# A change to a kernel

A Trainium2 kernel in Tile for eight cores. Each change is traced through the code before it is run; then its result is given, and at the end why.

## The inputs

From the reference program:

~~~python
kernel_name = 'mk_audio_tower_d1_tok_audfeat768_r4_2f3e78'
~~~

The reference program's inputs, by name, type and shape, before any split over the cores:

~~~text
x: bfloat16 [4, 750, 192]
L0_tok_gamma: bfloat16 [192]
L0_tok_beta: bfloat16 [192]
L0_tok_w: bfloat16 [192]
L0_tok_b: bfloat16 [1]
L0_attn_Wq: bfloat16 [192, 192]
L0_attn_Wk: bfloat16 [192, 192]
L0_attn_Wv: bfloat16 [192, 192]
L0_attn_Wproj: bfloat16 [192, 192]
L0_ffn_Wg: bfloat16 [192, 8]
L0_ffn_W1: bfloat16 [8, 192, 768]
L0_ffn_b1: bfloat16 [8, 768]
L0_ffn_W2: bfloat16 [8, 768, 192]
L0_ffn_b2: bfloat16 [8, 192]
~~~

## The kernel

This version passes the check below.

~~~python
import contextlib
import numpy as np
import ml_dtypes
import concourse.bass as bass
import concourse.tile as tile
from concourse import mybir
F32 = mybir.dt.float32
BF = mybir.dt.bfloat16
F16 = mybir.dt.float16
U32 = mybir.dt.uint32
OP = mybir.AluOpType
ACTF = mybir.ActivationFunctionType
NB, N, D, KEEP = 4, 750, 192, 525
PT, NCH = 125, 6
NH, HD = 12, 16
C = 528
Q = 264
E, DF, NM = 8, 768, 6
DG = D + 16
class Half:
    def __init__(self, name, j0, n, T, chunks):
        self.name, self.j0, self.n, self.T, self.TP, self.chunks = name, j0, n, T, n // T, chunks
HA = Half("A", 0, 128, 1, (0, 1))
HB = Half("B", 128, 136, 2, (2, 3, 4))
def input_shard_spec():
    return {"x": (("core_a", "core_b"), None, None)}
def _consts():
    bf = ml_dtypes.bfloat16
    fold = np.zeros((128, 128), np.float32)
    for k in range(128):
        for m in range(128):
            if k // 32 == m // 32 and k % 16 == m % 16:
                fold[k, m] = 1
    i2 = np.concatenate([np.eye(64), np.eye(64)], 0).astype(np.float32)
    perm = np.zeros((192, 384), np.float32)
    for h in range(NH):
        base = (h // 4) * 128 + (h % 4) * 32
        for d in range(HD):
            perm[h * 16 + d, base + d] = 1
            if d % 2 == 0:
                perm[h * 16 + d + 1, base + 16 + d] = -1
            else:
                perm[h * 16 + d - 1, base + 16 + d] = 1
    permk = np.zeros((128, 768), np.float32)
    permk[:96, :384] = perm[:96]
    permk[:96, 384:] = perm[96:]
    sel = np.zeros((128, 1024), np.float32)
    for e in range(8):
        sel[e, 128 * e:128 * e + 128] = 1
    io8 = np.tile(np.arange(8, dtype=np.float32)[None], (128, 1))
    cb = np.concatenate([permk, fold, i2, sel, io8], 1).astype(bf)
    tab = np.zeros((8, 128, 592), np.float16)
    cs = np.zeros((8, 128, C), np.float32)
    freq = 1.0 / 10000.0 ** (np.arange(8, dtype=np.float32) / 8)
    for pid in range(8):
        h = pid % 2
        pos = np.arange(C) ^ h
        tab[pid, :, :C] = pos
        tab[pid, :, C:] = pos[:128, None] <= (2 * np.arange(64) + h)[None, :]
        ang = pos[None, :].astype(np.float32) * freq[:, None].astype(np.float32)
        for s in range(4):
            for d in range(16):
                cs[pid, 32 * s + d] = np.cos(ang[d // 2])
                cs[pid, 32 * s + 16 + d] = np.sin(ang[d // 2])
    return cb, tab, cs
def weave(*plan):
    for gen, k in plan:
        i = 0
        while k is None or i < k:
            if next(gen, "end") == "end":
                break
            i += 1
def run(gen):
    for _ in gen:
        pass
def kernel(tc, ins, outs):
    nc = tc.nc
    out = outs[0]
    cb_np, tab_np, cs_np = _consts()
    d_cb = nc.inline_tensor(cb_np, name="cst_bf")
    d_tab = nc.inline_tensor(tab_np, name="cst_tab")
    d_cs = nc.inline_tensor(cs_np, name="cst_cs")
    MM = nc.tensor.matmul
    st = contextlib.ExitStack()
    with st:
        con = st.enter_context(tc.sbuf_pool(name="con", bufs=1))
        wk = st.enter_context(tc.sbuf_pool(name="wk", bufs=1))
        ps = st.enter_context(tc.psum_pool(name="ps", bufs=1))
        def sbank(p, name):
            return ps.tile([p, 512], F32, name=name, tag="s", bufs=4)
        def bank(p, name, tag):
            return ps.tile([p, 512], F32, name=name, tag=tag, bufs=1)
        everyA = con.tile([HA.TP, 8, D], BF, name="everyA")
        everyB = con.tile([HB.TP, 2, 8, D], BF, name="everyB")
        xg = con.tile([PT, NCH, DG], BF, name="xg")
        x = xg[:, :, 0:D]
        xsrc = ins["x"][0].rearrange("(c p) d -> p c d", p=PT)
        nc.sync.dma_start(out=x[:, 0:3, :], in_=xsrc[:, 0:3, :])
        nc.scalar.dma_start(out=x[:, 3:6, :], in_=xsrc[:, 3:6, :])
        gcol = con.tile([96, 2, 2], BF, name="gcol")
        nc.sync.dma_start(out=gcol[:, 0, :], in_=ins["L0_tok_gamma"][:].rearrange("(k p) -> p k", p=96))
        nc.sync.dma_start(out=gcol[:, 1, :], in_=ins["L0_tok_w"][:].rearrange("(k p) -> p k", p=96))
        wgn = con.tile([96, 2, 8], BF, name="wgn")
        nc.sync.dma_start(out=wgn[:], in_=ins["L0_ffn_Wg"][:, :].rearrange("(k p) e -> p k e", p=96))
        pid = nc.sync.partition_id()
        cb = con.tile([128, cb_np.shape[1]], BF, name="cb")
        wqkv = {}
        for nm in ("Wk", "Wq", "Wv", "Wproj"):
            wqkv[nm] = con.tile([96, 2, D], BF, name=nm)
        def wload(nm):
            nc.sync.dma_start(out=wqkv[nm][:], in_=ins["L0_attn_" + nm][:, :].rearrange("(k p) d -> p k d", p=96))
        wload("Wk")
        nc.sync.dma_start(out=cb[:], in_=d_cb[:, :])
        tab = con.tile([128, 592], F16, name="tab")
        nc.sync.dma_start(out=tab[:], in_=d_tab[bass.ds(pid, 1), :, :].rearrange("a p f -> (a p) f"))
        wload("Wq")
        wload("Wv")
        cs = con.tile([128, C], F32, name="cs")
        nc.sync.dma_start(out=cs[:], in_=d_cs[bass.ds(pid, 1), :, :].rearrange("a p f -> (a p) f"))
        wload("Wproj")
        b2s = con.tile([8, D], BF, name="b2s")
        nc.sync.dma_start(out=b2s[:], in_=ins["L0_ffn_b2"][:, :])
        w1a = con.tile([128, E, DF], BF, name="w1a")
        w1b = con.tile([65, E, DF], BF, name="w1b")
        w2 = con.tile([128, E, NM, D], BF, name="w2")
        nc.sync.dma_start(out=w1b[64:65, :, :], in_=ins["L0_ffn_b1"][:, :].unsqueeze(0))
        for g in range(4):
            es = slice(2 * g, 2 * g + 2)
            nc.sync.dma_start(out=w1a[:, es, :], in_=ins["L0_ffn_W1"][es, 0:128, :].rearrange("e p f -> p e f"))
            nc.sync.dma_start(out=w1b[0:64, es, :], in_=ins["L0_ffn_W1"][es, 128:192, :].rearrange("e p f -> p e f"))
            for e in (2 * g, 2 * g + 1):
                nc.sync.dma_start(out=w2[:, e, :, :], in_=ins["L0_ffn_W2"][e].rearrange("(m p) d -> p m d", p=128))
        perm = cb[:96, 0:768].rearrange("p (k f) -> p k f", k=2)
        fold = cb[:, 768:896]
        i2 = cb[:, 896:960]
        sel = cb[0:8, 960:1984]
        iota8 = cb[:, 1984:1992]
        iota = tab[:PT, 0:C]
        mask = tab[:, C:C + 64]
        ident = con.tile([128, 128], BF, name="ident")
        nc.gpsimd.memset(ident[:], 0.0)
        nc.gpsimd.affine_select(out=ident[:], in_=ident[:], pattern=[[1, 128]], compare_op=OP.not_equal,
                                fill=1.0, base=0, channel_multiplier=-1)
        warm = con.tile([1, 8], F32, name="warm")
        nc.vector.memset(warm[:], 0.0)
        nc.scalar.activation(out=warm[:], in_=warm[:], func=ACTF.Erf)
        dummy = con.tile([128, 512], BF, name="dummy")
        nc.vector.memset(dummy[:], 0.0)
        onesb = con.tile([128, 128], BF, name="onesb")
        nc.vector.memset(onesb[:], 1.0)
        mones = con.tile([PT, 1], BF, name="mones")
        nc.vector.memset(mones[:], -1.0)
        mhalf = con.tile([128, NCH], F32, name="mhalf")
        nc.vector.memset(mhalf[:], -0.5)
        identf = con.tile([PT, PT], F32, name="identf")
        nc.gpsimd.tensor_copy(out=identf[:], in_=ident[:PT, :PT])
        rbase = con.tile([PT, NCH], F32, name="rbase")
        nc.gpsimd.iota(rbase[:], pattern=[[PT, NCH]], base=0, channel_multiplier=1, allow_small_or_imprecise_dtypes=True)
        vx = con.tile([128, 5, NH, 32], BF, name="vx")
        xn2s = {}
        for H in (HA, HB):
            xn2s[H] = con.tile([H.TP, H.T, 256], BF, name="xn2" + H.name)
        front = tc.manual_schedule(engines={mybir.EngineType.PE, mybir.EngineType.Activation, mybir.EngineType.DVE, mybir.EngineType.Pool})
        front.__enter__()
        pw = bank(128, "pwarm", "z")
        def busy(k):
            for _ in range(k):
                MM(pw[:], lhsT=dummy[:, 0:128], rhs=dummy[:], start=True, stop=True)
        busy(5)
        def heat(p, k, w=512):
            for _ in range(k):
                MM(p[:, 0:w], lhsT=dummy[:, 0:p.shape[0]], rhs=dummy[:, 0:w], start=True, stop=True)
        xt = con.tile([96, 2, N], BF, name="xt")
        gw32 = wk.tile([96, 2], F32, name="gw32")
        gwr = wk.tile([96, 2, 2], BF, name="gwr")
        bst = wk.tile([PT, NCH, 6], F32, name="bst")
        mv = wk.tile([PT, NCH, 2], F32, name="mv")
        for hf in range(2):
            p = [sbank(96, "pxt") for _ in range(2)]
            for c in range(3):
                for io in range(2):
                    MM(p[io][:, PT * c:PT * c + PT], lhsT=x[:, 3 * hf + c, 96 * io:96 * io + 96], rhs=ident[:PT, :PT], start=True, stop=True)
            for io in range(2):
                nc.scalar.copy(out=xt[:, io, 375 * hf:375 * hf + 375], in_=p[io][:, 0:375])
            for c in range(3):
                nc.vector.bn_stats(out=bst[:, 3 * hf + c, :], in_=x[:, 3 * hf + c, :])
            if hf == 0:
                nc.vector.tensor_tensor(out=gw32[:], in0=gcol[:, 0, :], in1=gcol[:, 1, :], op=OP.mult)
                nc.vector.tensor_copy(out=gwr[:, :, 0], in_=gw32[:])
                nc.vector.tensor_tensor(out=gwr[:, :, 1], in0=gw32[:], in1=gwr[:, :, 0], op=OP.subtract)
            busy(2)
        for c in range(NCH):
            nc.vector.bn_aggr(out=mv[:, c, :], in_=bst[:, c, :])
        pd = bank(PT, "pd", "m")
        for c in [NCH] + list(range(NCH)):
            for io in range(2):
                l = xt[:, io, PT * c:PT * c + PT] if c < NCH else onesb[:96, 0:PT]
                MM(pd[:, 2 * c:2 * c + 2], lhsT=l, rhs=gwr[:, io, :], start=(io == 0), stop=(io == 1))
        busy(4)
        ve = wk.tile([PT, NCH], F32, name="ve")
        nc.vector.tensor_scalar(out=ve[:], in0=mv[:, :, 1], scalar1=1e-5, scalar2=None, op0=OP.add)
        rv = wk.tile([PT, NCH], F32, name="rv")
        nc.vector.reciprocal(out=rv[:], in_=ve[:])
        dcp = wk.tile([PT, NCH + 1, 2], F32, name="dcp")
        nc.vector.tensor_copy(out=dcp[:].rearrange("p a b -> p (a b)"), in_=pd[:, 0:14])
        ds = wk.tile([PT, NCH + 1], F32, name="ds")
        nc.vector.tensor_tensor(out=ds[:], in0=dcp[:, :, 0], in1=dcp[:, :, 1], op=OP.add)
        nd = wk.tile([PT, NCH], F32, name="nd")
        nc.vector.scalar_tensor_tensor(out=nd[:], in0=mv[:, :, 0], scalar=ds[:, NCH:NCH + 1], in1=ds[:, 0:NCH], op0=OP.mult, op1=OP.subtract)
        dr = wk.tile([PT, NCH], F32, name="dr")
        nc.vector.scalar_tensor_tensor(out=dr[:], in0=nd[:], scalar=-1.0, in1=rv[:], op0=OP.mult, op1=OP.mult)
        ab = wk.tile([PT, NCH], F32, name="ab")
        nc.vector.scalar_tensor_tensor(out=ab[:], in0=nd[:], scalar=-1.0, in1=nd[:], op0=OP.mult, op1=OP.max)
        key = wk.tile([PT, NCH], F32, name="key")
        nc.vector.tensor_tensor(out=key[:], in0=ab[:], in1=dr[:], op=OP.mult)
        nkey = wk.tile([PT, NCH], F32, name="nkey")
        nc.vector.tensor_scalar(out=nkey[:], in0=key[:], scalar1=-1.0, scalar2=None, op0=OP.mult)
        def split(dst, src):
            nc.vector.tensor_copy(out=dst[:, :, 0:8], in_=src)
            nc.vector.tensor_tensor(out=dst[:, :, 8:16], in0=src, in1=dst[:, :, 0:8], op=OP.subtract)
        pg = bank(96, "pg", "Y")
        for k in range(2):
            MM(pg[:, 0:8], lhsT=onesb[:96, 0:96], rhs=wgn[:, k, :], start=(k == 0), stop=(k == 1))
        wgc = wk.tile([96, 2, 8], F32, name="wgc")
        nc.vector.scalar_tensor_tensor(out=wgc[:], in0=pg[:, 0:8].unsqueeze(1).to_broadcast([96, 2, 8]), scalar=-1.0 / D, in1=wgn[:], op0=OP.mult, op1=OP.add)
        wgh = wk.tile([96, 2, 16], BF, name="wgh")
        split(wgh, wgc[:])
        wpt = con.tile([96, 2, DG], BF, name="wpt")
        rstd = wk.tile([PT, NCH], F32, name="rstd")
        nc.gpsimd.tensor_tensor(out=rstd[:], in0=ve[:], in1=mhalf[:PT, :], op=OP.pow)
        nmr = wk.tile([PT, NCH], F32, name="nmr")
        nc.gpsimd.tensor_tensor(out=nmr[:], in0=mv[:, :, 0], in1=rstd[:], op=OP.mult)
        nc.gpsimd.tensor_scalar(out=nmr[:], in0=nmr[:], scalar1=-1.0, scalar2=None, op0=OP.mult)
        nc.gpsimd.memset(vx[:], 1.0)
        kps = [sbank(PT, "kps") for _ in range(2)]
        kv = [k[:].rearrange("p (c b) -> p c b", b=128)[:, :, 0:PT] for k in kps]
        for c in reversed(range(NCH)):
            MM(kv[c // 4][:, c % 4, :], lhsT=key[:, c:c + 1].to_broadcast([PT, PT]), rhs=identf[:], start=True, stop=True)
        sbc = wk.tile([PT, NCH, PT], F32, name="sbc")
        xn = con.tile([PT, NCH, D], BF, name="xn")
        def norm(c):
            nc.scalar.activation(out=xn[:, c, :], in_=x[:, c, :], func=ACTF.Identity, bias=nmr[:, c:c + 1], scale=rstd[:, c:c + 1])
        norm(0)
        nc.scalar.copy(out=sbc[:, 4:6, :], in_=kv[1][:, 0:2, :])
        norm(1)
        nc.scalar.copy(out=sbc[:, 0:4, :], in_=kv[0])
        G = wk.tile([PT, NCH, NCH, PT], BF, name="G")
        U = wk.tile([PT, NCH, PT], BF, name="U")
        acc = wk.tile([PT, NCH], F32, name="acc")
        for c in reversed(range(NCH)):
            nc.vector.tensor_scalar(out=G[:, c, c:NCH, :], in0=sbc[:, c:NCH, :], scalar1=key[:, c:c + 1], scalar2=0.0,
                                    op0=OP.is_gt, op1=OP.add, accum_out=acc[:, c:c + 1])
        for lo in (3, 0):
            for c in range(lo, lo + 3):
                nc.scalar.activation(out=U[:, c, :], in_=sbc[:, c, :], func=ACTF.Sign, bias=nkey[:, c:c + 1])
            nc.scalar.activation(out=U[:, lo:lo + 3, :], in_=U[:, lo:lo + 3, :], func=ACTF.Square)
            nc.gpsimd.affine_select(out=U[:, lo:lo + 3, :], in_=U[:, lo:lo + 3, :], pattern=[[0, 3], [1, PT]], compare_op=OP.is_gt, fill=0.0, base=0, channel_multiplier=-1)
        for c in range(2, NCH):
            norm(c)
        for H in (HA, HB):
            nc.gpsimd.memset(xn2s[H][:, :, 192:193], 1.0)
            nc.gpsimd.memset(xn2s[H][:, :, 193:256], 0.0)
        def stack_w(nm):
            w = wqkv[nm]
            p = [sbank(96, "pw") for _ in range(2)]
            o = con.tile([96, 2, 384], BF, name="st" + nm)
            for io in range(2):
                for k in range(2):
                    MM(p[io][:, 0:384], lhsT=w[:, k, 96 * io:96 * io + 96], rhs=perm[:, k, :], start=(k == 0), stop=(k == 1))
                nc.scalar.copy(out=o[:, io, :], in_=p[io][:, 0:384])
            return o
        def transpose_w(nm, o, tag):
            p = bank(96, "pt" + nm, tag)
            for io in range(2):
                for k in range(2):
                    MM(p[:, 192 * io + 96 * k:192 * io + 96 * k + 96], lhsT=wqkv[nm][:, k, 96 * io:96 * io + 96], rhs=ident[:96, :96], start=True, stop=True)
            nc.scalar.copy(out=o, in_=p[:, 0:384].rearrange("p (a b) -> p a b", a=2))
        wks = stack_w("Wk")
        wqs = stack_w("Wq")
        wvt = con.tile([96, 2, D], BF, name="wvt")
        transpose_w("Wv", wvt[:], "h")
        transpose_w("Wproj", wpt[:, :, 0:D], "Y")
        pr = bank(PT, "pr", "m")
        for k in range(2):
            for ko in range(2):
                MM(pr[:96, 32 + 16 * k:48 + 16 * k], lhsT=wqkv["Wproj"][:, ko, 96 * k:96 * k + 96], rhs=wgh[:, ko, :], start=(ko == 0), stop=(ko == 1))
        for c in range(NCH):
            for io in range(2):
                MM(pr[:, 128 + 16 * c:144 + 16 * c], lhsT=xt[:, io, PT * c:PT * c + PT], rhs=wgh[:, io, :], start=(io == 0), stop=(io == 1))
        first = True
        for c in reversed(range(NCH)):
            for c2 in range(c + 1, NCH):
                MM(pr[:, c2:c2 + 1], lhsT=G[:, c, c2, :], rhs=mones[:], start=first, stop=False, skip_group_check=True)
                first = False
            if c == 1:
                busy(1)
                for cc_ in (3, 4, 5, 0, 1, 2):
                    MM(pr[:, cc_:cc_ + 1], lhsT=U[:, cc_, :], rhs=mones[:], start=False, stop=False, skip_group_check=True)
            elif c:
                busy(1 if c > 3 else 2 if c == 2 else 1)
        busy(2)
        rb = wk.tile([PT, NCH], F32, name="rb")
        nc.vector.tensor_tensor(out=rb[:], in0=acc[:], in1=rbase[:], op=OP.add)
        rank = wk.tile([PT, NCH], F32, name="rank")
        nc.vector.tensor_tensor(out=rank[:], in0=pr[:, 0:NCH], in1=rb[:], op=OP.add)
        P = con.tile([PT, NCH, C], BF, name="P")
        for lo, hi in ((0, 256), (256, C)):
            for c in range(NCH):
                nc.vector.tensor_scalar(out=P[:, c, lo:hi], in0=iota[:, lo:hi], scalar1=rank[:, c:c + 1], scalar2=None, op0=OP.is_equal)
        front.__exit__(None, None, None)
        xnt = con.tile([96, 2, C], BF, name="xnt")
        kt = con.tile([128, 3, C], BF, name="kt")
        qt = con.tile([128, 3, Q], BF, name="qt")
        def permute(H):
            c0, nc_ = 2 * H.j0, 2 * H.n
            if H is HA:
                p = [sbank(96, "px") for _ in range(2)]
                for c in range(NCH):
                    for io in range(2):
                        MM(p[io][:, 0:nc_], lhsT=xn[:, c, 96 * io:96 * io + 96], rhs=P[:, c, c0:c0 + nc_], start=(c == 0), stop=(c == NCH - 1))
                nc.scalar.copy(out=xnt[:, 0, c0:c0 + nc_], in_=p[0][:, 0:nc_])
                nc.scalar.copy(out=xnt[:, 1, c0:c0 + nc_], in_=p[1][:, 0:nc_])
                heat(bank(128, "heat", "z"), 2)
                return
            p = [bank(96, "px", "m"), bank(96, "px", "h")]
            for io in range(2):
                for c in range(NCH):
                    MM(p[io][:, 0:nc_], lhsT=xn[:, c, 96 * io:96 * io + 96], rhs=P[:, c, c0:c0 + nc_], start=(c == 0), stop=(c == NCH - 1))
                    if c == 2:
                        yield
                nc.scalar.copy(out=xnt[:, io, c0:c0 + nc_], in_=p[io][:, 0:nc_])
                yield
        def qkv(H):
            c0, nc_, n = 2 * H.j0, 2 * H.n, H.n
            p = sbank(128, "pqa")
            for j in range(3):
                for io in range(2):
                    MM(p[:, n * j:n * j + n], lhsT=wqs[:, io, 128 * j:128 * j + 128], rhs=xnt[:, io, c0:c0 + nc_:2], start=(io == 0), stop=(io == 1))
            qa = wk.tile([128, 3, n], BF, name="qa", tag="qa", bufs=2)
            nc.vector.tensor_tensor(out=qa[:], in0=p[:, 0:3 * n].rearrange("p (a b) -> p a b", a=3),
                                    in1=cs[:, c0:c0 + nc_:2].unsqueeze(1).to_broadcast([128, 3, n]), op=OP.mult)
            yield
            for j in range(3):
                p = sbank(128, "pk")
                for io in range(2):
                    MM(p[:, 0:nc_], lhsT=wks[:, io, 128 * j:128 * j + 128], rhs=xnt[:, io, c0:c0 + nc_], start=(io == 0), stop=(io == 1))
                nc.vector.tensor_tensor(out=kt[:, j, c0:c0 + nc_], in0=p[:, 0:nc_], in1=cs[:, c0:c0 + nc_], op=OP.mult)
            yield
            pf = bank(128, "pq", "z")
            MM(pf[:, 0:3 * n], lhsT=fold, rhs=qa[:].rearrange("p a b -> p (a b)"), start=True, stop=True)
            nc.scalar.copy(out=qt[:, :, H.j0:H.j0 + n], in_=pf[:, 0:3 * n].rearrange("p (a b) -> p a b", a=3))
            yield
            pv = bank(128, "pvv", "z")
            for i, c in enumerate(H.chunks[:2]):
                for io in range(2):
                    MM(pv[:, D * i:D * i + D], lhsT=xnt[:, io, 128 * c:128 * c + 128], rhs=wvt[:, io, :], start=(io == 0), stop=(io == 1))
            for i, c in enumerate(H.chunks[:2]):
                nc.scalar.copy(out=vx[:, c, :, 0:16], in_=pv[:, D * i:D * i + D].rearrange("p (h d) -> p h d", h=NH))
            if len(H.chunks) > 2:
                pv = bank(128, "pv4", "z")
                for io in range(2):
                    MM(pv[0:16, 0:D], lhsT=xnt[:, io, 512:528], rhs=wvt[:, io, :], start=(io == 0), stop=(io == 1))
                nc.scalar.copy(out=vx[0:16, 4, :, 0:16], in_=pv[0:16, 0:D].rearrange("p (h d) -> p h d", h=NH))
            yield
        def router_terms():
            wpg = wk.tile([96, 2, 8], F32, name="wpg")
            nc.vector.reduce_sum(out=wpg[:], in_=pr[:96, 32:64].rearrange("p (k s e) -> p k e s", k=2, s=2), axis=mybir.AxisListType.X)
            split(wpt[:, :, D:DG], wpg[:])
            xwg = wk.tile([PT, NCH, 8], F32, name="xwg")
            nc.vector.reduce_sum(out=xwg[:], in_=pr[:, 128:224].rearrange("p (k s e) -> p k e s", k=NCH, s=2), axis=mybir.AxisListType.X)
            split(xg[:, :, D:DG], xwg[:])
        def attention(H, S):
            n = H.n
            last = H.chunks[-1]
            todo = [(c, sp) for c in range(last + 1) for sp in range(2)]
            def geo(c):
                q0 = max(H.j0, 64 * c)
                return q0, H.j0 + n - q0, (128 if c < 4 else 16)
            def weights(c, sp):
                q0, m, nk = geo(c)
                p = [sbank(128, "psc") for _ in range(2)]
                for j in range(3):
                    for s in range(2):
                        r = 32 * (2 * sp + s)
                        MM(p[s][:nk, j * m:j * m + m], lhsT=kt[r:r + 32, j, 128 * c:128 * c + nk], rhs=qt[r:r + 32, j, q0:q0 + m], start=True, stop=True)
                ws = []
                dg = min(64, m) if 64 * c >= H.j0 else 0
                for s in range(2):
                    w32 = wk.tile([128, 3, m], F32, name="w32", tag="w32", bufs=4)
                    nc.scalar.activation(out=w32[:nk].rearrange("p a b -> p (a b)"), in_=p[s][:nk, 0:3 * m], func=ACTF.Erf, scale=0.25)
                    w = wk.tile([128, 3, m], BF, name="w", tag="w", bufs=8)
                    if dg:
                        nc.vector.scalar_tensor_tensor(out=w[:nk, :, 0:dg], in0=w32[:nk, :, 0:dg], scalar=1.0,
                                                       in1=mask[:nk, 0:dg].unsqueeze(1).to_broadcast([nk, 3, dg]), op0=OP.add, op1=OP.mult)
                    if m > dg:
                        nc.vector.tensor_scalar(out=w[:nk, :, dg:m], in0=w32[:nk, :, dg:m], scalar1=1.0, scalar2=None, op0=OP.add)
                    ws.append(w)
                return ws
            def av(c, sp, ws):
                if "Y" not in S:
                    S["Y"] = bank(128, "Y", "Y")
                Y = S["Y"]
                q0, m, nk = geo(c)
                for j in range(3):
                    for s in range(2):
                        sl = 2 * sp + s
                        MM(Y[32 * sl:32 * sl + 32, j * n + q0 - H.j0:j * n + n], lhsT=vx[:nk, c, 4 * j + sl, :], rhs=ws[s][:nk, j, :],
                           start=(c == 0 and j == 0), stop=(c == last), tile_position=(0, 32 * sl), skip_group_check=True)
            held = []
            def score():
                if todo:
                    held.append((*todo[0], weights(*todo[0])))
                    todo.pop(0)
            def mix():
                if held:
                    av(*held.pop(0))
            return score, mix
        def chain_begin(H, S):
            T, TP = H.T, H.TP
            h = bank(TP, "hps", "h")
            S["h"] = h
            for t in range(T):
                for c in range(NCH):
                    a = 2 * (H.j0 + t)
                    MM(h[:, DG * t:DG * t + DG], lhsT=P[:, c, a:a + 2 * T * (TP - 1) + 1:2 * T], rhs=xg[:, c, :],
                       start=(t == 0 and c == 0), stop=False, skip_group_check=True)
        def chain(H, S, heats):
            T, TP, n, nm = H.T, H.TP, H.n, H.name
            Y = S["Y"]
            ysb = wk.tile([128, 3, n], BF, name="ysb" + nm)
            nc.scalar.copy(out=ysb[:].rearrange("p a b -> p (a b)"), in_=Y[:, 0:3 * n])
            yield
            pt = [bank(TP, "pty", "m" if t == 0 else "Y") for t in range(T)]
            heat(pt[0], heats[0])
            for t in range(T):
                for j in range(3):
                    MM(pt[t][:, 128 * j:128 * j + 128], lhsT=ysb[:, j, t::T], rhs=ident[:], start=True, stop=True)
            den = wk.tile([TP, T, NH], F32, name="den" + nm)
            pv = [pt[t][:, 0:384].rearrange("p (h x) -> p h x", x=32) for t in range(T)]
            for t in range(T):
                nc.vector.tensor_scalar(out=den[:, t, :], in0=pv[t][:, :, 16], scalar1=1e-6, scalar2=None, op0=OP.max)
            rec = wk.tile([TP, T, NH], F32, name="rec" + nm)
            nc.vector.reciprocal(out=rec[:], in_=den[:])
            yn = wk.tile([TP, T, D], BF, name="yn" + nm)
            for t in range(T):
                nc.vector.tensor_tensor(out=yn[:, t, :].rearrange("p (h d) -> p h d", h=NH), in0=pv[t][:, :, 0:16],
                                        in1=rec[:, t, :].unsqueeze(2).to_broadcast([TP, NH, 16]), op=OP.mult)
            yield
            p = bank(96, "pyt", "m")
            heat(p, heats[1])
            for k in range(2):
                for t in range(T):
                    o = n * k + TP * t
                    MM(p[:, o:o + TP], lhsT=yn[:, t, 96 * k:96 * k + 96], rhs=ident[:TP, :TP], start=True, stop=True)
            yt = wk.tile([96, 2, n], BF, name="yt" + nm)
            nc.scalar.copy(out=yt[:].rearrange("p a b -> p (a b)"), in_=p[:, 0:2 * n])
            yield
            h = S["h"]
            for t in range(T):
                for k in range(2):
                    MM(h[:, DG * t:DG * t + DG], lhsT=yt[:, k, TP * t:TP * t + TP], rhs=wpt[:, k, :], start=False, stop=(k == 1), skip_group_check=True)
            bs = wk.tile([TP, T, 6], F32, name="bs" + nm)
            mv2 = wk.tile([TP, T, 2], F32, name="mv2" + nm)
            for t in range(T):
                nc.vector.bn_stats(out=bs[:, t, :], in_=h[:, DG * t:DG * t + D])
            for t in range(T):
                nc.vector.bn_aggr(out=mv2[:, t, :], in_=bs[:, t, :])
            ve2 = wk.tile([TP, T], F32, name="ve2" + nm)
            nc.vector.tensor_scalar(out=ve2[:], in0=mv2[:, :, 1], scalar1=1e-5, scalar2=None, op0=OP.add)
            rs2 = wk.tile([TP, T], F32, name="rs2" + nm)
            nc.gpsimd.tensor_tensor(out=rs2[:], in0=ve2[:], in1=mhalf[:TP, 0:T], op=OP.pow)
            hv = h[:, 0:DG * T].rearrange("p (t c) -> p t c", t=T)
            lg = wk.tile([TP, T, 8], F32, name="lg" + nm)
            nc.vector.reduce_sum(out=lg[:], in_=hv[:, :, D:DG].rearrange("p t (s e) -> p t e s", s=2), axis=mybir.AxisListType.X)
            m8 = wk.tile([TP, T, 8], F32, name="m8" + nm)
            ix = wk.tile([TP, T, 8], U32, name="ix" + nm)
            for t in range(T):
                nc.vector.max(out=m8[:, t, :], in_=lg[:, t, :])
            for t in range(T):
                nc.vector.max_index(out=ix[:, t, :], in_max=m8[:, t, :], in_values=lg[:, t, :])
            df = wk.tile([TP, T], F32, name="df" + nm)
            nc.vector.tensor_tensor(out=df[:], in0=m8[:, :, 0], in1=m8[:, :, 1], op=OP.subtract)
            ixf = wk.tile([TP, T, 2], F32, name="ixf" + nm)
            nc.vector.tensor_copy(out=ixf[:], in_=ix[:, :, 0:2])
            dz = wk.tile([TP, T], F32, name="dz" + nm)
            nc.vector.tensor_tensor(out=dz[:], in0=df[:], in1=rs2[:], op=OP.mult)
            sg = wk.tile([TP, 2, T], F32, name="sg" + nm)
            nc.scalar.activation(out=sg[:, 0, :], in_=dz[:], func=ACTF.Sigmoid)
            nc.scalar.activation(out=sg[:, 1, :], in_=dz[:], func=ACTF.Sigmoid, scale=-1.0)
            xn2 = xn2s[H]
            for t in range(T):
                nc.vector.tensor_scalar(out=xn2[:, t, 0:192], in0=h[:, DG * t:DG * t + D], scalar1=mv2[:, t, 0:1], scalar2=rs2[:, t:t + 1], op0=OP.subtract, op1=OP.mult)
            cwa = wk.tile([TP, 2, T, 8], F32, name="cwa" + nm)
            cw = wk.tile([TP, T, 8], BF, name="cw" + nm)
            for t in range(T):
                for i in range(2):
                    nc.vector.tensor_scalar(out=cwa[:, i, t, :], in0=iota8[:TP, :], scalar1=ixf[:, t, i:i + 1], scalar2=sg[:, i, t:t + 1], op0=OP.is_equal, op1=OP.mult)
            nc.vector.tensor_tensor(out=cw[:], in0=cwa[:, 0], in1=cwa[:, 1], op=OP.add)
            hsb = con.tile([TP, T, D], F32, name="hsb" + nm)
            S["hsb"] = hsb
            nc.scalar.copy(out=hsb[:], in_=hv[:, :, 0:D])
            yield
            p = bank(128, "pa", "m")
            heat(p, heats[2])
            for i in range(2):
                for t in range(T):
                    o = n * i + TP * t
                    MM(p[:, o:o + TP], lhsT=xn2[:, t, 128 * i:128 * i + 128], rhs=ident[:TP, :TP], start=True, stop=True)
            xab = con.tile([128, 2, n], BF, name="xab" + nm)
            S["xab"] = xab
            nc.scalar.copy(out=xab[:].rearrange("p a b -> p (a b)"), in_=p[:, 0:2 * n])
            yield
            p = bank(8, "pct", "m")
            heat(p, heats[3])
            for t in range(T):
                MM(p[:, TP * t:TP * t + TP], lhsT=cw[:, t, :], rhs=ident[:TP, :TP], start=True, stop=True)
            cwt = con.tile([8, n], BF, name="cwt" + nm)
            S["cwt"] = cwt
            nc.vector.tensor_copy(out=cwt[:], in_=p[:, 0:n])
            yield
            cbc = con.tile([128, E, n], BF, name="cbc" + nm)
            xe = con.tile([128, E, 2, n], BF, name="xe" + nm)
            S["xe"] = xe
            def weigh(e):
                eng = nc.vector if e % 2 == 0 else nc.gpsimd
                eng.tensor_tensor(out=xe[:, e], in0=xab[:], in1=cbc[:, e, :].unsqueeze(1).to_broadcast([128, 2, n]), op=OP.mult)
            for e0 in (0, 3, 6):
                es = range(e0, min(e0 + 3, E))
                p = bank(128, "pcb", "m")
                for e in es:
                    MM(p[:, n * (e - e0):n * (e - e0 + 1)], lhsT=sel[:, 128 * e:128 * e + 128], rhs=cwt[:], start=True, stop=True)
                nc.scalar.copy(out=cbc[:, e0:e0 + len(es), :].rearrange("p a b -> p (a b)"), in_=p[:, 0:n * len(es)])
                for e in es:
                    weigh(e)
                yield
        def moe(H, S):
            T, TP, n, nm = H.T, H.TP, H.n, H.name
            xe, cwt, hsb = (S[k] for k in ("xe", "cwt", "hsb"))
            z = bank(128, "z", "z")
            hT = {}
            def up(e):
                p = [sbank(128, "hp") for _ in range(2)]
                h = wk.tile([128, NM, n], BF, name="hT", tag="hT", bufs=3)
                for m in range(NM):
                    for k in range(2):
                        for c in range(2):
                            w = (w1a if k == 0 else w1b)[:, e, 128 * m + 64 * c:128 * m + 64 * c + 64]
                            r = xe[:, e, 0, :] if k == 0 else xe[0:65, e, 1, :]
                            MM(p[m // 3][64 * c:64 * c + 64, n * (m % 3):n * (m % 3) + n], lhsT=w, rhs=r, start=(m % 3 == 0 and k == 0), stop=(k == 1),
                               tile_position=(0, 64 * c), skip_group_check=True)
                nc.scalar.activation(out=h[:, 0:3, :].rearrange("p a b -> p (a b)"), in_=p[0][:, 0:3 * n], func=ACTF.Relu)
                nc.vector.tensor_scalar(out=h[:, 3:6, :].rearrange("p a b -> p (a b)"), in0=p[1][:, 0:3 * n], scalar1=0.0, scalar2=None, op0=OP.max)
                hT[e] = h
            def down(e):
                h = hT[e]
                for g in range(0, NM, 2):
                    for m, d in ((g, 0), (g, 1), (g + 1, 0), (g + 1, 1), (g, 2), (g + 1, 2)):
                        o = 64 * (d if d < 2 else m % 2)
                        zz = z[o:o + 64, 0:n] if d < 2 else z[o:o + 64, n:2 * n]
                        MM(zz, lhsT=w2[:, e, m, 64 * d:64 * d + 64], rhs=h[:, m, :], start=(e == 0 and m == 0 and d < 2), stop=False,
                           tile_position=(0, o), skip_group_check=True)
            up(0)
            yield
            for e in range(1, E):
                up(e)
                yield
                down(e - 1)
                yield
            down(E - 1)
            for d in range(3):
                o = 64 * (d % 2)
                zz = z[o:o + 64, 0:n] if d < 2 else z[o:o + 64, n:2 * n]
                MM(zz, lhsT=b2s[:, 64 * d:64 * d + 64], rhs=cwt[:], start=False, stop=True, tile_position=(0, o), skip_group_check=True)
            yield
            zs = wk.tile([128, 2, n], BF, name="zs" + nm)
            nc.scalar.copy(out=zs[:, 0, :], in_=z[:, 0:n])
            nc.vector.tensor_copy(out=zs[:, 1, :], in_=z[:, n:2 * n])
            fin = con.tile([TP, T, D], BF, name="fin" + nm)
            p = bank(TP, "pf", "m")
            for t in range(T):
                MM(p[:, D * t:D * t + 128], lhsT=zs[:, 0, TP * t:TP * t + TP], rhs=ident[:], start=True, stop=True)
                MM(p[:, D * t + 128:D * t + 192], lhsT=zs[:, 1, TP * t:TP * t + TP], rhs=i2, start=True, stop=True)
            nc.vector.tensor_tensor(out=fin[:].rearrange("p a b -> p (a b)"), in0=p[:, 0:D * T], in1=hsb[:].rearrange("p a b -> p (a b)"), op=OP.add)
            S["fin"] = fin
            yield
        with tc.collective(replica_groups=[list(range(8))], shared_outs=[everyA[:], everyB[:]], sems=2) as cc:
            SA, SB = {}, {}
            middle = tc.manual_schedule(engines={mybir.EngineType.PE})
            middle.__enter__()
            run(permute(HA))
            pB, qA, qB = permute(HB), qkv(HA), qkv(HB)
            def go(*gens):
                for g in gens:
                    if callable(g):
                        g()
                    else:
                        next(g, None)
            PA, VA = attention(HA, SA)
            PB, VB = attention(HB, SB)
            cA, cB = chain(HA, SA, (0, 0, 0, 0)), chain(HB, SB, (0, 0, 0, 0))
            mA = moe(HA, SA)
            go(qA, qA, pB, pB, qA, pB, pB, PA, qA, qB, PA, qB, VA, PA, qB, VA, PA, qB, VA, VA)
            go(cA)
            router_terms()
            hz = bank(128, "heatz", "z")
            def hot(k):
                return lambda: heat(hz, k)
            chain_begin(HA, SA)
            go(PB, cA, PB, hot(2), cA, VB, cA, PB, VB, hot(2), PB, VB, hot(1), cA, lambda: chain_begin(HB, SB), cA, hot(1), PB, VB, cA, hot(2), PB, VB, cA, hot(3))
            go(PB, VB, cA, hot(2), mA, PB, VB, mA, PB, VB, mA, VB, mA, VB, cB, mA)
            for _ in range(12):
                go(mA, cB)
            run(cB)
            run(mA)
            inc = cc.remote_dma_broadcast_einops(everyA[:], SA["fin"][:, 0, :], remote_sem=cc.sems[0], repeat="R p f -> S p R f")
            mb = moe(HB, SB)
            for _ in range(6):
                next(mb)
            cc.wait_inc(cc.sems[0], inc, acquire=[everyA[:]])
            nc.sync.dma_start(out=out[:, 0:256, :].rearrange("b (p h) d -> p b (h d)", h=2), in_=everyA[:].rearrange("p (b h) d -> p b (h d)", h=2))
            run(mb)
            inc = 0
            for t in range(2):
                inc += cc.remote_dma_broadcast_einops(everyB[:, t], SB["fin"][:, t, :], remote_sem=cc.sems[1], repeat="R p f -> S p R f")
            middle.__exit__(None, None, None)
            cc.wait_inc(cc.sems[1], inc, acquire=[everyB[:]])
        for t in range(2):
            eng = nc.sync if t == 0 else nc.scalar
            eng.dma_start(out=out[:, 256:524, :].rearrange("b (p t h) d -> t p b (h d)", t=2, h=2)[t], in_=everyB[0:67, t].rearrange("p (b h) d -> p b (h d)", h=2))
        nc.sync.dma_start(out=out[:, 524, :].unsqueeze(0), in_=everyB[67:68, 0, 0:8:2, :])
~~~

## The check

Each version is built for the chip and then run in the instruction-level simulator with its race detector on. The run must end, and the outputs must be finite and agree with the reference within bounds. A version can fail by a data race, a semaphore race, a deadlock, NaN or inf, wrong values, a read of memory that it has not written, or a refusal by the build. The simulator fills memory that was never written with NaN and refuses most reads of bytes that still belong to an earlier tile. Tile gives a tile its slot at its first write; tiles of one tag take their slots in the order in which the code first writes them, while other ready work may be reordered; a deadlock over slots is found when the kernel is built.

## Change 1, to the kernel above

~~~diff
--- before.py
+++ after.py
@@ -350,14 +350,14 @@
             MM(pf[:, 0:3 * n], lhsT=fold, rhs=qa[:].rearrange("p a b -> p (a b)"), start=True, stop=True)
             nc.scalar.copy(out=qt[:, :, H.j0:H.j0 + n], in_=pf[:, 0:3 * n].rearrange("p (a b) -> p a b", a=3))
             yield
-            pv = bank(128, "pvv", "z")
+            pv = bank(128, "pvv", "Y") if H is HA else sbank(128, "pvv")
             for i, c in enumerate(H.chunks[:2]):
                 for io in range(2):
                     MM(pv[:, D * i:D * i + D], lhsT=xnt[:, io, 128 * c:128 * c + 128], rhs=wvt[:, io, :], start=(io == 0), stop=(io == 1))
             for i, c in enumerate(H.chunks[:2]):
                 nc.scalar.copy(out=vx[:, c, :, 0:16], in_=pv[:, D * i:D * i + D].rearrange("p (h d) -> p h d", h=NH))
             if len(H.chunks) > 2:
-                pv = bank(128, "pv4", "z")
+                pv = sbank(128, "pv4")
                 for io in range(2):
                     MM(pv[0:16, 0:D], lhsT=xnt[:, io, 512:528], rhs=wvt[:, io, :], start=(io == 0), stop=(io == 1))
                 nc.scalar.copy(out=vx[0:16, 4, :, 0:16], in_=pv[0:16, 0:D].rearrange("p (h d) -> p h d", h=NH))
@@ -396,24 +396,25 @@
                         nc.vector.tensor_scalar(out=w[:nk, :, dg:m], in0=w32[:nk, :, dg:m], scalar1=1.0, scalar2=None, op0=OP.add)
                     ws.append(w)
                 return ws
-            def av(c, sp, ws):
+            def av(c, ws):
                 if "Y" not in S:
                     S["Y"] = bank(128, "Y", "Y")
                 Y = S["Y"]
                 q0, m, nk = geo(c)
                 for j in range(3):
-                    for s in range(2):
-                        sl = 2 * sp + s
-                        MM(Y[32 * sl:32 * sl + 32, j * n + q0 - H.j0:j * n + n], lhsT=vx[:nk, c, 4 * j + sl, :], rhs=ws[s][:nk, j, :],
+                    for sl in range(4):
+                        MM(Y[32 * sl:32 * sl + 32, j * n + q0 - H.j0:j * n + n], lhsT=vx[:nk, c, 4 * j + sl, :], rhs=ws[sl][:nk, j, :],
                            start=(c == 0 and j == 0), stop=(c == last), tile_position=(0, 32 * sl), skip_group_check=True)
             held = []
             def score():
                 if todo:
-                    held.append((*todo[0], weights(*todo[0])))
-                    todo.pop(0)
+                    c, sp = todo.pop(0)
+                    held.append(weights(c, sp))
+            done = []
             def mix():
-                if held:
-                    av(*held.pop(0))
+                if len(held) >= 2:
+                    av(len(done), held.pop(0) + held.pop(0))
+                    done.append(1)
             return score, mix
         def chain_begin(H, S):
             T, TP = H.T, H.TP
@@ -599,17 +600,16 @@
             PB, VB = attention(HB, SB)
             cA, cB = chain(HA, SA, (0, 0, 0, 0)), chain(HB, SB, (0, 0, 0, 0))
             mA = moe(HA, SA)
-            go(qA, qA, pB, pB, qA, pB, pB, PA, qA, qB, PA, qB, VA, PA, qB, VA, PA, qB, VA, VA)
+            go(qA, qA, pB, pB, qA, pB, pB, PA, qA, qB, PA, qB, VA, PA, PA, qB, VA)
             go(cA)
             router_terms()
             hz = bank(128, "heatz", "z")
             def hot(k):
                 return lambda: heat(hz, k)
             chain_begin(HA, SA)
-            go(PB, cA, PB, hot(2), cA, VB, cA, PB, VB, hot(2), PB, VB, hot(1), cA, lambda: chain_begin(HB, SB), cA, hot(1), PB, VB, cA, hot(2), PB, VB, cA, hot(3))
-            go(PB, VB, cA, hot(2), mA, PB, VB, mA, PB, VB, mA, VB, mA, VB, cB, mA)
-            for _ in range(12):
-                go(mA, cB)
+            go(qB, cA, PB, PB, cA, hot(1), cA, PB, VB, PB, hot(2), cA, cA, PB, VB, cA, PB, hot(1), cA, VB, PB, hot(2), mA)
+            go(cA, mA, PB, mA, VB, PB, mA, PB, mA, VB, mA, VB)
+            go(cB, mA, lambda: chain_begin(HB, SB), cB, mA, mA, cB, mA, cB, mA, mA, mA, cB, mA, cB, mA, cB, mA, cB)
             run(cB)
             run(mA)
             inc = cc.remote_dma_broadcast_einops(everyA[:], SA["fin"][:, 0, :], remote_sem=cc.sems[0], repeat="R p f -> S p R f")
~~~

### Trace

1. The hunks, in order.
 - `qkv`: `pvv` leaves tag "z" for tag "Y" (HA) or tag "s" (HB), and `pv4` leaves "z" for "s".
 - `av`: it takes four weight tiles and walks `j`, then `sl` in 0..3. It writes the four 32-partition quadrants of the Y bank.
 - `score`/`mix`: `held` now keeps lists of two tiles. `mix` consumes two entries and takes `c` from `len(done)`.
 - The plan: the `go(...)` lists are reordered. The fourth `qB` moves behind `hz`, and `chain_begin(HB, SB)` moves behind the first `cB`. The 12-trip loop is replaced by an explicit list.

2. Generator counts come first, because a generator left short would leave buffers unwritten.
 - `permute(HB)` yields 4 times, and the first list has four `pB`, the last before the first `qB`. Both `xnt` halves are therefore traced before use.
 - `qkv` yields 4 times. `qA` appears four times. `qB` appears three times in the first list and once at the head of the second list.
 - `PA` appears 4 times for HA's 2 chunks × 2 `sp`. `PB` must reach 5×2 = 10: seven in the second list, three in the third, total 10.

3. Does `mix` ever find fewer than two entries where a real mix is needed? It would then silently skip a chunk.
 - HA: PA, PA, VA takes c=0. PA, PA, VA takes c=1. Both are done.
 - HB, first trip: PB, PB, PB, VB leaves held 3→1, c=0. PB, PB, VB goes 3→1, c=1. PB, VB goes 2→0, c=2. PB leaves 1.
 - Third list: PB makes 2 and VB takes c=3. PB, PB and VB take c=4, the last chunk. The final VB finds `held` empty and does nothing.
 - All five HB chunks are mixed before the first `cB` reads `S["Y"]`.

4. Are the weights matched to their heads? `todo` runs (0,0),(0,1),(1,0) and so on. `held.pop(0) + held.pop(0)` evaluates left first, giving sp=0's s=0,1 and then sp=1's s=0,1. `ws[sl]` with `sl = 2*sp + s` is the same tile as before. `len(done)` is 0..4 in chunk order, so `c` agrees.

5. PSUM flags in Y. `start=(c == 0 and j == 0)` now falls on four matmuls, one per quadrant, ahead of every j=1. The Trainium skill's PSUM page says a first-flag matmul clears bits over the whole bank, but only on the quadrants it writes. So sl=1's start leaves sl=0's bits alone.
 - Within a quadrant the start at j=0 precedes j=1 and j=2, which find clear bits and overwrite.
 - c=0 covers every column: q0 = j0, so HB has 3×136 = 408 columns. Later chunks add.
 - All four column tiles share row position 0, so no two different row tiles write this bank concurrently through this loop.

6. Tag "Y" order: `pg`, the Wproj transpose, `pvv` (HA), Y of A, Y of B, then `pty` t=1 of B.
 - `pvv` is first written at the fourth `qA`, before the first VA. Its two ACT copies into `vx` release it, and they wait for nothing later.
 - Y of A is released by the `ysb` copy in `go(cA)`. Y of B is first written at the first VB, well after.
 - HA has T=1, so its `pty` uses "m" only. No circular wait arises.

7. Tag "z": `pwarm`, `heat`, `pq` A, `pq` B, `hz`, the MoE `z`. Could the late fourth `qB` collide with `hz`? It no longer uses "z": `sbank(128, "pvv")` and `sbank(128, "pv4")` take "s".
 - The last `hot` in the second list is just before the first `mA`. `z` of the MoE is first written by `down(0)` at the third `mA`. `hz` is dead by then.

8. Tag "s", 4 banks, all first written by the PE in traced order. `pvv` uses 384 of 512 columns, and `pv4` uses 16 partitions × 192. Both are drained by ACT copies whose inputs are ready.
 - The HB copies write `vx` chunks 2, 3 and 4. The fourth `qB` is traced before any VB, and c=2 comes at the third VB, so the read-after-write is tracked.

9. SBUF slots behind it: "w" has 8, "w32" has 4. Held peaks at three entries, six `w` tiles. PA 3 and 4 use tiles 5 to 8, and the first two pairs are consumed by VAs that precede the first PB on the PE.
 - At PB number k, the slot's former owner is four scores older. For PB 5 that is PB 1, consumed by the first VB, already issued. For PB 8 it is PB 4, consumed by the second VB. For PB 10 it is PB 6, consumed by the third. No later PE instruction is needed to free a slot.

10. `chain` has 9 yields. `cA`: one alone, then seven in the second list (2 to 8), and the ninth opens the third list.
 - Step 7 sets `S["xe"]`, and the first `mA` comes after step 8. `up(0)` therefore has `xe[:, 0]`. `up(1)` comes at `mA` 2, after step 9, so experts 6 and 7 are also traced before any `up` that reads them.
 - `chain_begin(HA, SA)` follows `router_terms()`, and step 4 of `cA` follows it.

11. `chain_begin(HB, SB)` needs tag "h" free. A's `h` is last read by the `hsb` copy and `xn2` in `cA` step 4, long before. `S["h"]` of B is read at `cB` step 4, the fourth `cB`, after the call.
 - B's h starts with t=0, c=0 on 68 partitions, three quadrants. t=1 finds clear bits, and step 4 adds to both.

12. `mA` has 17 yields: 1 + 5 + 10 = 16 by the end of the fourth list, and `run(mA)` gives the final one. `cB` gets 8, and `run(cB)` the ninth.
 - On tag "m" the order is `pcb` of B's last trip, then `pf` of A, each drained by ACT or DVE without needing later PE work.
 - `px` in "m" still waits for `pr`'s release. `router_terms` reads on DVE, which the PE-only manual section does not order, and its reads need nothing behind `px`. That ordering closes.
 - `hT` has 3 slots: `up(3)` wants `up(0)`'s, freed by `down(0)`, issued two steps earlier.

13. Operands: `pvv` is read by ACT from PSUM into SBUF, which is legal. Widths are one bank or less. No GpSimd or DMA access to PSUM is added, and no semaphore count changes.

14. Weighing. No count falls short, no slot cycle appears and the accumulation flags keep their scope. The riskiest new access is the HB `pvv`/`pv4` write into "s" after `hz` has been declared. It is closed by `sbank(128, "pvv")` together with the fourth `qB` standing ahead of every VB. The forecast is that the version runs and agrees with the reference.

Verdict before the run: it passes the check (chance of passing: 91 in 100).

### Result

The version passed the check.

## Why change 1 passed

A near version deadlocked:

~~~text
concourse.bass_interp.DeadlockException: Deadlock detected!
Tile pv4_630 (needed by I-631, InstMatmult from kernel.py::362) is waiting for a slot of tag 'h' of pool 'ps' (bufs=1); all of that tag's slots are held by hps_616.
If the tiles on a line above must be live at the same time, raise bufs= for their tag or give some of them another tag.
Core 0, ins I-632, InstMatmult from kernel.py::362 deadlocked waiting for instruction I-631, InstMatmult from kernel.py::362 to start in instruction I-632
Core 0, ins I-633, InstTensorCopy from kernel.py::363 deadlocked waiting for instruction I-632, InstMatmult from kernel.py::362 to complete in instruction I-633
[cut]
~~~

From that version to this one:

~~~diff
--- before.py
+++ after.py
@@ -351,5 +351,5 @@
             nc.scalar.copy(out=qt[:, :, H.j0:H.j0 + n], in_=pf[:, 0:3 * n].rearrange("p (a b) -> p a b", a=3))
             yield
-            pv = bank(128, "pvv", "Y" if H is HA else "m")
+            pv = bank(128, "pvv", "Y") if H is HA else sbank(128, "pvv")
             for i, c in enumerate(H.chunks[:2]):
                 for io in range(2):
@@ -358,5 +358,5 @@
                 nc.scalar.copy(out=vx[:, c, :, 0:16], in_=pv[:, D * i:D * i + D].rearrange("p (h d) -> p h d", h=NH))
             if len(H.chunks) > 2:
-                pv = bank(128, "pv4", "h")
+                pv = sbank(128, "pv4")
                 for io in range(2):
                     MM(pv[0:16, 0:D], lhsT=xnt[:, io, 512:528], rhs=wvt[:, io, :], start=(io == 0), stop=(io == 1))
~~~

The version holds because the fourth `qB` now takes its PSUM from tag "s". The plan puts that `qB` after `chain_begin(HA, SA)`, so A's `hps` already holds the only slot of tag "h". That slot is freed by A's `hsb` copy and `xn2` reads in `cA` step 4, which need the matmuls of `cA` steps 2 to 4. `middle` fixes the PE order, and those matmuls stand behind the fourth `qB`.

The near version had `pv4` on "h". The message says `pv4_630` waits for a slot of tag 'h' (bufs=1) held by `hps_616`. The PE could not pass that matmul to reach the ones that free the slot.

`sbank(128, "pv4")` removes the cycle. The four "s" tiles just before HB's `pvv` are score banks, drained by ACT into `w32`. By then every `VA` stands ahead on the PE, so their release needs no later matmul. HB's `pvv` moved from "m" to "s" too, but the message blames only `pv4`.

The deciding rule comes from the code and the message: in a fixed PE order, a single-slot tile must not be awaited ahead of the PE work that releases its holder.

On a chip. No chip run of this version is shown, and a pass in the simulator leaves that open.

The trace in hindsight. The forecast was right. Step 8 decides it, with step 9 for the `w` slots: "Both are drained by ACT copies" and no later PE work is needed. Neither step names `hps` as the tile the new place in the plan had to avoid; step 11 looks at "h" only for B.

Step 12, "`down(0)`, issued two steps earlier": false; `down(0)` is the third `mA` and `up(3)` the sixth, three steps apart.

The other counts recompute. The pass settles the doubts over slots in tags "s", "Y", "z" and "m".

To carry over. When a PSUM tile's step is moved later in a fixed PE order, list which tile then holds each single-slot tag it might use, and check that the instructions releasing that holder depend on no matmul queued behind the new one.
